# A change to a kernel

A Trainium2 kernel in Tile for eight cores. Each change is traced through the code before it is run; then its result is given, and at the end why.

## The inputs

From the reference program:

~~~python
kernel_name = 'mk_prb_d1_jaxref_r8_5b882e'
~~~

The reference program's inputs, by name, type and shape, before any split over the cores:

~~~text
L0_attn_x: bfloat16 [16, 256, 128]
L0_attn_Wq: bfloat16 [128, 128]
L0_attn_bq: bfloat16 [128]
L0_attn_Wk: bfloat16 [128, 128]
L0_attn_bk: bfloat16 [128]
L0_attn_Wv: bfloat16 [128, 128]
L0_attn_bv: bfloat16 [128]
L0_attn_Wo: bfloat16 [128, 128]
L0_attn_bo: bfloat16 [128]
L0_attn_phase_modulators: bfloat16 [16, 16]
L0_attn_interference_weights: bfloat16 [16]
L0_ffn_gate_w: bfloat16 [8, 128]
L0_ffn_w1: bfloat16 [8, 128, 512]
L0_ffn_b1: bfloat16 [8, 512]
L0_ffn_w2: bfloat16 [8, 512, 128]
L0_ffn_b2: bfloat16 [8, 128]
~~~

## The kernel

This version passes the check below. Parts that the changes do not touch are left out, as marked.

~~~python
import numpy as np
import concourse.bass as bass
import concourse.tile as tile
from concourse import mybir
from concourse.masks import make_identity
DT = mybir.dt
ALU = mybir.AluOpType
ACT = mybir.ActivationFunctionType
AX = mybir.AxisListType
BF, F32, I32, I16 = DT.bfloat16, DT.float32, DT.int32, DT.int16
ALL = ("core_a", "core_b", "hbm")
NB, SEQ, EMB = 16, 256, 128
NT = NB * SEQ // 128
WL, HD, HPC = 16, 8, 2
NE, DFF, CAP = 8, 512, 640
CB = 8
CT = CB * 2
PIECES = ((0, 0, 2), (0, 2, 8), (1, 0, 8), (0, 8, 16), (1, 8, 14), (1, 14, 16))
SENDS = {3: (0, 8), 4: (8, 14), 5: (14, 16)}
# ... lines 20 to 30 stand in the diff
        self.eng, self.cost, self.t = eng, cost, 0.0
    def __getattr__(self, name):
        call = getattr(self.eng, name)
        def issue(**kw):
            self.t += self.cost(name, kw)
            return call(**kw)
        return issue
def _fast(ap):
    return ap is None or (ap.dtype in (BF, I16) and "PSUM" not in str(ap.space))
def vector_cost(name, kw):
# ... lines 41 to 43 left out
    if name == "reciprocal":
        return 65.0 + 6.25 * n
    ptr = 60.0 if any(not isinstance(kw.get(z), (int, float, type(None))) for z in ("scalar1", "scalar2", "scalar")) else 0.0
    if name == "tensor_copy":
        return 65.0 + (0.53 if kw["in_"].dtype in (BF, I16) else 1.04) * n
# ... lines 49 to 69 left out
def kernel(tc, ins, outs):
    nc = tc.nc
    ins = {k: v[tuple(slice(None) for _ in v.shape)] for k, v in ins.items()}
    V, G = Paced(nc.vector, vector_cost), Paced(nc.gpsimd, pool_cost)
    S, PE = nc.scalar, nc.tensor
    x = ins["L0_attn_x"]
    out = outs[0][:, :, :]
    groups = [list(range(8))]
# ... lines 78 to 88 left out
    ):
        xs = cp.tile([128, NT, EMB], BF, name="xs")
        xv = x.rearrange("b (t p) e -> p (b t) e", p=128)
        wqk = cp.tile([128, 128], BF, name="wqk")
        bqk = cp.tile([128, 1], BF, name="bqk")
        wv = cp.tile([128, HPC * HD], BF, name="wv")
# ... lines 95 to 97 left out
        xo = cp.tile([128, 4, EMB], BF, name="xo")
        gw = cp.tile([NE, EMB], BF, name="gw")
        b1r = cp.tile([32, 128], BF, name="b1r")
        b2r = cp.tile([NE, EMB], BF, name="b2r")
        bvc = cp.tile([128, 1], BF, name="bvc")
        bor = cp.tile([1, EMB], BF, name="bor")
        wo = cp.tile([128, EMB], BF, name="wo")
        w1s = cp.tile([128, NE, DFF], BF, name="w1s")
        w2s = cp.tile([128, NE, 4, EMB], BF, name="w2s")
        ident = cp.tile([128, 128], BF, name="ident")
        v9 = cp.tile([128, NT, HPC, HD + 1], BF, name="v9")
# ... lines 109 to 121 left out
        iw16 = cp.tile([128, WL], F32, name="iw16")
        def rest_of_loads():
            for a, b in ((4, 10), (10, 16), (16, 24), (24, 32)):
                nc.sync.dma_start(out=xs[:, a:b, :], in_=xv[:, a:b, :])
            nc.sync.dma_start(out=gw[:], in_=ins["L0_ffn_gate_w"])
            nc.sync.dma_start(out=b1r[:], in_=ins["L0_ffn_b1"].rearrange("e (j f) -> (e j) f", f=128))
            nc.sync.dma_start(out=b2r[:], in_=ins["L0_ffn_b2"])
            nc.sync.dma_start(out=bvc[:], in_=ins["L0_attn_bv"].unsqueeze(1))
            nc.sync.dma_start(out=bor[:], in_=ins["L0_attn_bo"].unsqueeze(0))
            nc.sync.dma_start(out=wo[:], in_=ins["L0_attn_Wo"])
            nc.sync.dma_start(out=w1s[:], in_=ins["L0_ffn_w1"].rearrange("e d f -> d e f"))
            for e in range(NE):
                nc.sync.dma_start(out=w2s[:, e], in_=ins["L0_ffn_w2"][e].rearrange("(j p) d -> p j d", p=128))
        def constants():
            nc.sync.dma_start(out=xs[:, 0:4, :], in_=xv[:, 0:4, :])
            nc.scalar.dma_start(out=pm[:], in_=ins["L0_attn_phase_modulators"].unsqueeze(0).broadcast_to([128, WL, HPC]))
            for j, nm in enumerate(("L0_attn_Wq", "L0_attn_Wk")):
                nc.sync.dma_start(out=wst[:, j], in_=ins[nm])
            nc.vector.memset(warm[:], 0.0)
            S.activation(out=warm[:], in_=warm[:], func=ACT.Sin)
            nc.vector.memset(bqk[:], 0.0)
            for j, nm in enumerate(("L0_attn_bq", "L0_attn_bk")):
                for h in range(HPC):
                    nc.sync.dma_start(out=bqk[64 * j + 32 * h : 64 * j + 32 * h + HD, :],
                                      in_=ins[nm][h * HD : (h + 1) * HD].unsqueeze(1))
            nc.sync.dma_start(out=wv[:], in_=ins["L0_attn_Wv"])
            nc.sync.dma_start(out=iwb[:], in_=ins["L0_attn_interference_weights"].unsqueeze(0).broadcast_to([128, WL]))
            nc.gpsimd.memset(wqk[:], 0.0)
            make_identity(nc, ident[:])
            G.tensor_copy(out=pmf[:].rearrange("p (h w) -> p w h", h=HPC), in_=pm[:])
            G.tensor_scalar(out=ki[:], in0=pmf[:], scalar1=float(1 / np.pi), scalar2=None, op0=ALU.mult)
            G.tensor_copy(out=kf[:], in_=ki[:])
            for c in (3.140625, float(np.pi - 3.140625)):
                G.tensor_scalar(out=k2[:], in0=kf[:], scalar1=c, scalar2=None, op0=ALU.mult)
                G.tensor_tensor(out=pmf[:], in0=pmf[:], in1=k2[:], op=ALU.subtract)
            S.activation(out=sn[:], in_=pmf[:], func=ACT.Sin)
            S.activation(out=warm[:], in_=warm[:], func=ACT.Exp)
            for j in range(2):
                G.tensor_copy(out=wqk[:, 64 * j : 64 * j + 64].rearrange("p (h c) -> p h c", h=2)[:, :, 0:HD],
                              in_=wst[:, j].rearrange("p (h d) -> p h d", h=HPC))
            G.tensor_tensor(out=sn[:], in0=sn[:], in1=sn[:], op=ALU.mult)
            G.tensor_scalar(out=scl[:], in0=sn[:], scalar1=-SCALE, scalar2=SCALE, op0=ALU.mult, op1=ALU.add)
            G.tensor_scalar(out=scb[:], in0=scl[:], scalar1=float(128.0 / np.log(2.0)), scalar2=None, op0=ALU.mult)
            nc.gpsimd.memset(v9[:], 1.0)
            nc.gpsimd.memset(hsel[:], 0.0)
            for h in range(HPC):
                nc.gpsimd.memset(hsel[32 * h : 32 * h + 32, h : h + 1], 1.0)
            G.tensor_scalar(out=iw16[:], in0=iwb[:], scalar1=1.0 / WL, scalar2=None, op0=ALU.mult)
        def ln_stats(src, n, tag):
# ... lines 171 to 176 stand in the diff
            V.tensor_tensor(out=df[:], in0=st[:, :, 1], in1=st[:, :, 4], op=ALU.subtract)
            vs = wp.tile([128, n], F32, name="vs" + tag)
            V.tensor_tensor(out=vs[:], in0=st[:, :, 2], in1=st[:, :, 5], op=ALU.add)
            V.tensor_tensor(out=df[:], in0=df[:], in1=df[:], op=ALU.mult)
            V.scalar_tensor_tensor(out=vs[:], in0=df[:], scalar=32.0, in1=vs[:], op0=ALU.mult, op1=ALU.add)
            V.tensor_scalar(out=vs[:], in0=vs[:], scalar1=1.0 / 128, scalar2=1e-5, op0=ALU.mult, op1=ALU.add)
            yi = wp.tile([128, n], I32, name="yi" + tag)
            V.tensor_scalar(out=yi[:], in0=vs[:].bitcast(I32), scalar1=1, scalar2=None, op0=ALU.arith_shift_right)
            V.tensor_scalar(out=yi[:], in0=yi[:], scalar1=-1.0, scalar2=float(0x5F3759DF), op0=ALU.mult, op1=ALU.add)
            rs = wp.tile([128, n], F32, name="rs" + tag)
            y = yi[:].bitcast(F32)
            for it in range(3):
                t = wp.tile([128, n], F32, name="nt" + tag)
                V.scalar_tensor_tensor(out=t[:], in0=y, scalar=-0.5, in1=y, op0=ALU.mult, op1=ALU.mult)
                V.tensor_tensor(out=t[:], in0=t[:], in1=vs[:], op=ALU.mult)
                V.scalar_tensor_tensor(out=rs[:], in0=t[:], scalar=1.5, in1=y, op0=ALU.add, op1=ALU.mult)
# ... lines 193 to 247 stand in the diff
            sq = wp.tile([64, 2, 512], BF, name="ge")
            V.tensor_tensor(out=sq[:, 0], in0=qT[:, cols], in1=qT[:, cols], op=ALU.mult)
            V.tensor_tensor(out=sq[:, 1], in0=kT[:, cols], in1=kT[:, cols], op=ALU.mult)
            pn = ps_m.tile([128, 4, 2, HPC], F32, name="mm")
            for t in range(4):
                for j in range(2):
                    PE.matmul(pn[:, t, j], lhsT=sq[:, j, 128 * t : 128 * t + 128], rhs=hsel[:], start=True, stop=True)
            yield
            V.tensor_copy(out=nrm[:, g : g + 4], in_=pn[:])
        def check_range():
            nb16 = cp.tile([128, NT * 2 * HPC], BF, name="nb16")
            V.tensor_scalar(out=nb16[:], in0=nrm[:].rearrange("p t j h -> p (t j h)"), scalar1=1.01, scalar2=None, op0=ALU.mult)
            pn = ps_m.tile([128, 128], BF, name="mm")
            PE.transpose(pn[:], nb16[:], ident[:])
            nmx = cp.tile([128, 1], BF, name="nmx")
            V.tensor_reduce(out=nmx[:], in_=pn[:], axis=AX.X, op=ALU.max)
            pr1 = ps_m.tile([1, 128], BF, name="mm")
            PE.transpose(pr1[:], nmx[:], ident[:])
            bm = cp.tile([1, NB, 2, HPC], F32, name="bm")
            pv4 = pr1[:].rearrange("p (b t j) -> p b t j", b=NB, t=2)
            row = cp.tile([1, NB, 2, 2 * HPC], F32, name="nrow")
            V.tensor_copy(out=row[:], in_=pv4)
            V.tensor_tensor(out=bm[:].rearrange("p b j h -> p b (j h)"), in0=row[:, :, 0], in1=row[:, :, 1], op=ALU.max)
            bp = cp.tile([1, NB, HPC], F32, name="bp")
            V.tensor_tensor(out=bp[:], in0=bm[:, :, 0], in1=bm[:, :, 1], op=ALU.mult)
            ok = cp.tile([1, NB, HPC], F32, name="okr")
            V.tensor_scalar(out=ok[:], in0=bp[:], scalar1=(SMAX / SCALE) ** 2, scalar2=None, op0=ALU.is_le)
            okm = cp.tile([1, 1], F32, name="okm")
# ... lines 276 to 299 stand in the diff
            onesb = cp.tile([128, 128], BF, name="onesb")
            nc.gpsimd.memset(onesb[:], 1.0)
            tri = cp.tile([128, 128], BF, name="tri")
            nc.gpsimd.memset(tri[:], 1.0)
            nc.gpsimd.affine_select(out=tri[:], in_=tri[:], compare_op=ALU.is_ge, fill=0.0, base=0,
                            pattern=[[1, 128]], channel_multiplier=-1)
            lt = cp.tile([128, 8, 8], F32, name="lt")
            nc.gpsimd.memset(lt[:], 1.0)
            nc.gpsimd.affine_select(out=lt[:], in_=lt[:], compare_op=ALU.is_gt, fill=0.0, base=0,
                            pattern=[[1, 8], [-1, 8]], channel_multiplier=0)
            sel = cp.tile([128, 8], F32, name="sel")
            G.tensor_copy(out=sel[:].unsqueeze(1), in_=lt[:, bass.ds(pid, 1), :])
            ewt = cp.tile([128, NE], F32, name="ewt")
# ... lines 313 to 319 stand in the diff
                                scalar2=nm[:, t : t + 1], op0=ALU.mult, op1=ALU.add)
            yield
            for g in range(0, NT, 8):
                two = norms(g), norms(g + 4)
                for z in two:
                    next(z)
                yield
                for z in two:
                    next(z, None)
            yield
            check_range()
            yield
            pg = ps_m.tile([128, 512], BF, name="mm")
            PE.transpose(pg[:, 0:NE], gw[:], ident[0:NE, 0:NE])
            PE.transpose(pg[:, 128:160], b1r[:], ident[0:32, 0:32])
            gT = cp.tile([128, NE], BF, name="gT")
            V.tensor_copy(out=gT[:], in_=pg[:, 0:NE])
            b1s = cp.tile([128, 32], F32, name="b1s")
            V.tensor_copy(out=b1s[:], in_=pg[:, 128:160])
            pt = ps_m.tile([128, 512], BF, name="mm")
            for t in range(4):
                PE.transpose(pt[:, 128 * t : 128 * t + 128], xo[:, t, :], ident[:])
            xoT = cp.tile([128, 512], BF, name="xoT")
            V.tensor_copy(out=xoT[:], in_=pt[:])
            pt2 = ps_m.tile([128, 512], BF, name="mm")
            for t in range(4):
                PE.transpose(pt2[:, 128 * t : 128 * t + 128], xno[:, t, :], ident[:])
            xnoT = cp.tile([128, 512], BF, name="xnoT")
            V.tensor_copy(out=xnoT[:], in_=pt2[:])
            yield
            pl = ps_m.tile([128, 5, NE], F32, name="mm")
            for t in range(4):
                PE.matmul(pl[:, t], lhsT=xoT[:, 128 * t : 128 * t + 128], rhs=gT[:], start=True, stop=True)
            PE.matmul(pl[:, 4], lhsT=onesb[:], rhs=gT[:], start=True, stop=True)
            gs = cp.tile([128, NE], F32, name="gs")
            V.tensor_scalar(out=gs[:], in0=pl[:, 4], scalar1=-0.5, scalar2=None, op0=ALU.mult)
            lgt = cp.tile([128, 4, NE], F32, name="lgt")
            for t in range(4):
                V.scalar_tensor_tensor(out=lgt[:, t], in0=gs[:], scalar=sm[:, t : t + 1], in1=pl[:, t], op0=ALU.mult, op1=ALU.add)
            V.tensor_tensor(out=lgt[:], in0=lgt[:], in1=rs[:].unsqueeze(2).broadcast_to([128, 4, NE]), op=ALU.mult)
            mx = cp.tile([128, 4], F32, name="mx")
            V.tensor_reduce(out=mx[:], in_=lgt[:], axis=AX.X, op=ALU.max)
            V.tensor_tensor(out=lgt[:], in0=lgt[:], in1=mx[:].unsqueeze(2).broadcast_to([128, 4, NE]), op=ALU.subtract)
            mk = cp.tile([128, 4, NE], F32, name="mk")
            V.scalar_tensor_tensor(out=mk[:], in0=lgt[:], scalar=0.0, in1=ewt[:].unsqueeze(1).broadcast_to([128, 4, NE]),
                                   op0=ALU.is_equal, op1=ALU.mult)
            fm = cp.tile([128, 4], F32, name="fm")
            V.tensor_reduce(out=fm[:], in_=mk[:], axis=AX.X, op=ALU.max)
            mkb = cp.tile([128, 4, NE], BF, name="mkb")
            V.tensor_tensor(out=mkb[:], in0=mk[:], in1=fm[:].unsqueeze(2).broadcast_to([128, 4, NE]), op=ALU.is_equal)
            for _ in range(2):
                yield
            ex = cp.tile([128, 4, NE], F32, name="ex")
            S.activation(out=ex[:], in_=lgt[:], func=ACT.Exp)
            zz = cp.tile([128, 4], F32, name="zz")
            V.tensor_reduce(out=zz[:], in_=ex[:], axis=AX.X, op=ALU.add)
            pr = cp.tile([128, 4], F32, name="pr")
            V.reciprocal(out=pr[:], in_=zz[:])
            yield
            pc = ps_m.tile([128, 5, NE], F32, name="mm")
            for t in range(4):
                PE.matmul(pc[:, 4], lhsT=onesb[:], rhs=mkb[:, t], start=(t == 0), stop=(t == 3))
            for t in range(4):
                for t2 in range(t + 1):
                    PE.matmul(pc[:, t], lhsT=(tri if t2 == t else onesb)[:], rhs=mkb[:, t2], start=(t2 == 0), stop=(t2 == t))
            V.tensor_copy(out=cnt[:, 0:NE], in_=pc[:, 4])
            rk = cp.tile([128, 4, NE], F32, name="rk")
            V.tensor_copy(out=rk[:], in_=pc[:, 0:4])
            cnt_all = cp.tile([128, 8, NE + 1], F32, name="cnt_all")
            with tc.collective(replica_groups=groups, shared_outs=[cnt_all[:]], sems=1) as cc:
                inc = cc.remote_dma_broadcast_einops(cnt_all[:], cnt[:], remote_sem=cc.sems[0], repeat="R p f -> S p R f")
                cc.wait_inc(cc.sems[0], inc, acquire=[cnt_all[:]])
            yield
            off = cp.tile([128, 8, NE], F32, name="off")
            for _ in range(3):
                yield
            V.tensor_reduce(out=flag[:], in_=cnt_all[0:1, :, NE], axis=AX.X, op=ALU.max)
            V.tensor_tensor(out=off[:], in0=cnt_all[:, :, 0:NE], in1=sel[:].unsqueeze(2).broadcast_to([128, 8, NE]), op=ALU.mult)
            offs = cp.tile([128, NE], F32, name="offs")
            V.tensor_reduce(out=offs[:], in_=off[:].rearrange("p r e -> p e r"), axis=AX.X, op=ALU.add)
            V.tensor_tensor(out=rk[:], in0=rk[:], in1=offs[:].unsqueeze(1).broadcast_to([128, 4, NE]), op=ALU.add)
            gate = cp.tile([128, 4, NE], F32, name="gate")
            V.scalar_tensor_tensor(out=gate[:], in0=rk[:], scalar=CAP + 0.5, in1=mkb[:], op0=ALU.is_lt, op1=ALU.mult)
            V.tensor_tensor(out=gate[:], in0=gate[:], in1=pr[:].unsqueeze(2).broadcast_to([128, 4, NE]), op=ALU.mult)
            bvr = cp.tile([128, 128], BF, name="bvr")
            V.tensor_scalar(out=bvr[:], in0=onesb[:], scalar1=bvc[:], scalar2=None, op0=ALU.mult)
            pb = ps_m.tile([128, 2, EMB], F32, name="mm")
            PE.matmul(pb[:, 0], lhsT=bvr[:], rhs=wo[:], start=True, stop=True)
            PE.matmul(pb[:, 1], lhsT=onesb[0:1, :], rhs=bor[:], start=True, stop=True)
            crow = cp.tile([128, EMB], F32, name="crow")
            V.tensor_scalar(out=crow[:], in0=pb[:, 0], scalar1=siw[:], scalar2=None, op0=ALU.mult)
            V.tensor_tensor(out=crow[:], in0=crow[:], in1=pb[:, 1], op=ALU.add)
            acc = cp.tile([128, 4, EMB], F32, name="macc")
            G.tensor_tensor(out=acc[:], in0=xo[:], in1=crow[:].unsqueeze(1).broadcast_to([128, 4, EMB]), op=ALU.add)
# ... lines 414 to 439 stand in the diff
            yield
        comb = cp.tile([128, NT, HPC, HD], BF, name="comb")
        ov = out.rearrange("b (t p) e -> p (b t) e", p=128)
        bav = base_all[:].rearrange("p r t e -> p (r t) e")
        def finish(b0, b1):
# ... lines 445 to 482 stand in the diff
        making = [0] * len(PIECES)
        held = 0
        cur, act = 0, 0.0
        def choose():
            t = max(V.t, G.t, act)
            for i in range(max(cur, 1), min(cur + 2, len(PIECES))):
                h, b0, b1 = PIECES[i]
                nw = CB // (b1 - b0)
                if not all((h, b) in traced for b in range(b0, b1)) or hi[i] - lo[i] < (4 if nw > 1 else 2) * nw:
                    continue
                need = 3.0 * nw * (b1 - b0) * 2 * SEQ + MARGIN
                if i > cur or t + need < act + (hi[i] - lo[i] - 1 - nw) * unit[i]:
                    return i, nw
            return None
        def offload():
            nonlocal held
            todo = []
            def start():
                nonlocal held
                if not todo:
                    pick = choose() if held < 2 else None
                    if pick is None:
                        return None
                    i, nw = pick
                    h, b0, b1 = PIECES[i]
                    nb = b1 - b0
                    hi[i] -= nw
                    making[i] += 1
                    held += 1
                    E = eo.tile([128, CB, 2, SEQ], BF, name="Eo")
                    ws = list(range(hi[i], hi[i] + nw))
                    item = [i, ws, E, nw * nb]
                    if nw == 1:
                        parts = [[(c, ws[0], c, nb // 2)] for c in (0, nb // 2)]
# ... lines 517 to 523 stand in the diff
                    col = h * WL + w
# ... lines 525 to 555 stand in the diff
                          start=(k0 + z == 0), stop=(k0 + z == WL - 1))
        def piece_done(i, accp):
            nonlocal fit
            h, b0, b1 = PIECES[i]
            V.tensor_copy(out=comb[:, 2 * b0 : 2 * b1, h, :], in_=accp.rearrange("p (t d) -> p t d", d=HD))
# ... lines 561 to 567 stand in the diff
            nb = b1 - b0
            n2 = 2 * nb
            gsz = min(8, 512 // (n2 * 9))
            accp = ps_a.tile([128, CT * HD], F32, name="accp")[:, 0 : n2 * HD]
# ... lines 572 to 581 stand in the diff
                    else:
                        pv = ps_pv.tile([128, gn * n2, HD + 1], F32, name="pv")
                    group.clear()
                group.append(w)
                for b in range(nb):
                    for qt in range(2):
# ... lines 588 to 609 stand in the diff
                    w = lo[cur]
                    lo[cur] += 1
                    E = ep.tile([128, CB, 2, SEQ], BF, name="E")
                    S.activation(out=E[:, 0:nb], in_=s_ap, func=ACT.Exp, scale=scl[:, h * WL + w : h * WL + w + 1])
                    V.t, G.t = max(V.t, act), max(G.t, act)
# ... lines 615 to 622 stand in the diff
                while ready[cur] and (ready[cur][0][0] + MARGIN < act or lo[cur] == hi[cur]):
                    _, ws, E = ready[cur].pop(0)
                    held -= 1
# ... lines 626 to 636 stand in the diff
                zs = cp.tile([128, HPC, 2, SEQ], F32, name="w2s")
                zqk = cp.tile([HD, HPC, 2, SEQ], BF, name="w1s")
                sb, ac = {}, {}
                for h in range(HPC):
                    zq, zk = zqk[:, h, 0], zqk[:, h, 1]
                    V.tensor_copy(out=zq, in_=qT[32 * h : 32 * h + HD, bass.ds(b * SEQ, SEQ)])
                    V.tensor_copy(out=zk, in_=kT[32 * h : 32 * h + HD, bass.ds(b * SEQ, SEQ)])
                    for qt in range(2):
                        ps = ps_s.tile([128, 2, SEQ], F32, name="ps")
                        PE.matmul(ps[:, 0], lhsT=zq[:, 128 * qt : 128 * qt + 128], rhs=zk, start=True, stop=True)
                        sb[h, qt] = zs[:, h, qt]
                        V.tensor_copy(out=sb[h, qt], in_=ps[:, 0])
                        ac[h, qt] = cp.tile([128, HD], F32, name=f"za{h}{qt}")
                        nc.vector.memset(ac[h, qt][:], 0.0)
                with tc.For_i(0, WL, 1) as w:
                    for h in range(HPC):
                        for qt in range(2):
                            def zt(name, dt=F32, n=SEQ):
                                return wp.tile([128, n], dt, name=name)
                            t, u, kq = zt("ge"), zt("ht0"), zt("ht1", I32)
                            V.tensor_scalar(out=t[:], in0=sb[h, qt], scalar1=scl[:, bass.ds(w + h * WL, 1)], scalar2=None, op0=ALU.mult)
# ... lines 658 to 662 left out
                            for c in (6.28125, float(2 * np.pi - 6.28125)):
                                V.scalar_tensor_tensor(out=u[:], in0=kf2[:], scalar=-c, in1=u[:], op0=ALU.mult, op1=ALU.add)
                            S.activation(out=u[:], in_=u[:], func=ACT.Sin, scale=0.5)
                            V.tensor_tensor(out=u[:], in0=u[:], in1=u[:], op=ALU.mult)
                            V.tensor_scalar(out=u[:], in0=u[:], scalar1=-2.0, scalar2=1.0, op0=ALU.mult, op1=ALU.add)
                            V.tensor_tensor(out=t[:], in0=t[:], in1=u[:], op=ALU.mult)
                            mxw = zt("r", F32, 1)
                            V.tensor_reduce(out=mxw[:], in_=t[:], axis=AX.X, op=ALU.max)
                            V.tensor_scalar(out=mxw[:], in0=mxw[:], scalar1=-1.0, scalar2=None, op0=ALU.mult)
                            e = zt("ht3", BF)
                            S.activation(out=e[:], in_=t[:], func=ACT.Exp, bias=mxw[:])
                            pe2 = ps_m.tile([128, 2, 128], BF, name="mm")
                            for kt in range(2):
                                PE.transpose(pe2[:, kt], e[:, 128 * kt : 128 * kt + 128], ident[:])
                            eT = wp.tile([128, 2, 128], BF, name="p0")
                            V.tensor_copy(out=eT[:], in_=pe2[:])
                            pvz = ps_pv.tile([128, HD + 1], F32, name="pv")
                            for kt in range(2):
                                PE.matmul(pvz[:], lhsT=eT[:, kt], rhs=v9[:, bass.ds(b * 2 + kt, 1), h, :], start=(kt == 0), stop=(kt == 1))
                            rz = zt("r", F32, 1)
                            V.reciprocal(out=rz[:], in_=pvz[:, HD : HD + 1])
                            V.tensor_tensor(out=rz[:], in0=rz[:], in1=iw16[:, bass.ds(w, 1)], op=ALU.mult)
                            V.scalar_tensor_tensor(out=ac[h, qt][:], in0=pvz[:, 0:HD], scalar=rz[:], in1=ac[h, qt][:],
# ... lines 686 to 692 left out
~~~

## The check

Each version is built for the chip and then run in the instruction-level simulator with its race detector on. The run must end, and the outputs must be finite and agree with the reference within bounds. A version can fail by a data race, a semaphore race, a deadlock, NaN or inf, wrong values, a read of memory that it has not written, or a refusal by the build. The simulator fills memory that was never written with NaN and refuses most reads of bytes that still belong to an earlier tile. Tile gives a tile its slot at its first write; tiles of one tag take their slots in the order in which the code first writes them, while other ready work may be reordered; a deadlock over slots is found when the kernel is built.

## Change 1, to the kernel above

~~~diff
--- before.py
+++ after.py
@@ -20,11 +20,16 @@
 SCALE = 1.0 / float(np.sqrt(HD))
 SMAX = 72.0
 KERR = 2.7e-18 * 1000000.0
-PUMP = {0: (0, 1, 3, 5, 8, 10, 12), 1: (0, 2, 4, 6, 8), 2: (1, 3, 5, 7)}
+SIDE = {
+    (0, 0): "L4 A4 A8 A12", (0, 1): "P0", (0, 2): "Q0", (0, 6): "B4", (0, 7): "X4 B8", (0, 8): "C4 X8", (0, 9): "D4 C8 B12",
+    (0, 10): "D8 X12", (0, 11): "C12", (0, 12): "D12",
+    (1, 0): "P4 L16", (1, 1): "Q4 P8 M16", (1, 2): "Q8 P12 A16", (1, 3): "Q12 B16 A20", (1, 4): "X16", (1, 5): "C16 B20 A24",
+    (1, 6): "D16 X20", (1, 7): "C20 B24 A28", (1, 8): "D20 X24", (1, 9): "C24 B28", (1, 10): "D24 X28", (1, 11): "C28",
+    (1, 12): "D28",
+    (2, 1): "P16", (2, 2): "Q16 P20", (2, 3): "Q20 P24", (2, 4): "Q24 P28", (2, 5): "Q28",
+}
 KR, KA, KB = 128.05771367, 2.38083855e-3, 0.47034186e-5
-DEFER = 4
-HASTE = 30
-AHEAD = 3000.0
+AHEAD = 0.0
 MARGIN = 2500.0
 class Paced:
     def __init__(self, eng, cost):
@@ -171,6 +176,7 @@
             st = wp.tile([128, n, 6], F32, name="st" + tag)
             for t in range(n):
                 V.bn_stats(out=st[:, t, :], in_=src[:, t, :])
+            yield
             sm = wp.tile([128, n], F32, name="sm" + tag)
             V.tensor_tensor(out=sm[:], in0=st[:, :, 1], in1=st[:, :, 4], op=ALU.add)
             df = wp.tile([128, n], F32, name="df" + tag)
@@ -193,55 +199,82 @@
                 y = rs[:]
             nm = wp.tile([128, n], F32, name="nm" + tag)
             V.scalar_tensor_tensor(out=nm[:], in0=sm[:], scalar=-0.5, in1=rs[:], op0=ALU.mult, op1=ALU.mult)
-            return sm, rs, nm
+            yield sm, rs, nm
+        traced = set()
         qT = cp.tile([64, NT * 128], BF, name="qT")
         kT = cp.tile([64, NT * 128], BF, name="kT")
         ssb = {}
         traced = set()
-        def scores(g, h, first=False):
+        st = {}
+        def scores(g, h):
+            st["ps", g] = []
             for b in (g // 2, g // 2 + 1):
-                key = (h, b // CB)
-                if key not in ssb:
-                    ssb[key] = sp.tile([128, CB, 2, SEQ], F32, name="s")
                 ps = ps_s.tile([128, 2, SEQ], F32, name="ps")
                 for kt in range(2):
                     PE.matmul(ps[:, kt], lhsT=kT[32 * h : 32 * h + HD, (2 * b + kt) * 128 : (2 * b + kt + 1) * 128],
                               rhs=qT[32 * h : 32 * h + HD, b * SEQ : (b + 1) * SEQ], start=True, stop=True)
+                st["ps", g].append(ps)
+        def scores_out(g, h, first=False):
+            for b, ps in zip((g // 2, g // 2 + 1), st["ps", g]):
+                key = (h, b // CB)
+                if key not in ssb:
+                    ssb[key] = sp.tile([128, CB, 2, SEQ], F32, name="s")
                 if first:
                     V.tensor_copy(out=ssb[key][:, b % CB, 0], in_=ps[:, 0])
                     S.copy(out=ssb[key][:, b % CB, 1], in_=ps[:, 1])
                 else:
                     V.tensor_copy(out=ssb[key][:, b % CB], in_=ps[:])
                 traced.add((h, b))
-        def qkv(g, rs, nm, i0, first=False):
-            xn = wp.tile([128, 4, EMB], BF, name="xn")
-            for t in range(4):
-                i = i0 + t
-                if first and t % 2:
-                    S.activation(out=xn[:, t, :], in_=xs[:, g + t, :], func=ACT.Identity, scale=rs[:, i : i + 1],
-                                 bias=nm[:, i : i + 1])
-                else:
-                    (V if first else G).tensor_scalar(out=xn[:, t, :], in0=xs[:, g + t, :], scalar1=rs[:, i : i + 1],
-                                                      scalar2=nm[:, i : i + 1], op0=ALU.mult, op1=ALU.add)
-            pt = ps_m.tile([128, 512], BF, name="mm")
-            for t in range(4):
-                PE.transpose(pt[:, 128 * t : 128 * t + 128], xn[:, t, :], ident[:])
-            xnT = wp.tile([128, 512], BF, name="xnT")
-            V.tensor_copy(out=xnT[:], in_=pt[:])
-            pq = ps_m.tile([128, 512], F32, name="mm")
-            PE.matmul(pq[:], lhsT=wqk[:], rhs=xnT[:], start=True, stop=True)
-            for o in ((0, 256), (256, 512)) if first else ((0, 512),):
-                cols = slice(g * 128 + o[0], g * 128 + o[1])
-                V.tensor_scalar(out=qT[:, cols], in0=pq[0:64, o[0] : o[1]], scalar1=bqk[0:64, :], scalar2=None, op0=ALU.add)
-                if first:
-                    S.activation(out=kT[:, cols], in_=pq[64:128, o[0] : o[1]], func=ACT.Identity, bias=bqk[64:128, :])
-                else:
-                    V.tensor_scalar(out=kT[:, cols], in0=pq[64:128, :], scalar1=bqk[64:128, :], scalar2=None, op0=ALU.add)
-            scores(g, 0, first)
-            pvv = ps_m.tile([128, 4, HPC, HD], F32, name="mm")
-            for t in range(4):
-                PE.matmul(pvv[:, t], lhsT=xnT[:, t * 128 : (t + 1) * 128], rhs=wv[:], start=True, stop=True)
-            V.tensor_copy(out=v9[:, g : g + 4, :, 0:HD], in_=pvv[:])
+        def stage(kind, g, first=False):
+            if kind == "L":
+                n = {0: 4, 4: 12, 16: 16}[g]
+                it = ln_stats(xs[:, g : g + n, :], n, f"_{g}")
+                st["ln"] = it if g == 16 else list(it)[-1]
+                st["g0"] = g
+                if g == 16:
+                    next(it)
+            elif kind == "M":
+                st["ln"] = list(st["ln"])[-1]
+            elif kind == "A":
+                _, rs, nm = st["ln"]
+                xn = st["xn", g] = wp.tile([128, 4, EMB], BF, name="xn")
+                for t in range(4):
+                    i = g - st["g0"] + t
+                    if first and t % 2:
+                        S.activation(out=xn[:, t, :], in_=xs[:, g + t, :], func=ACT.Identity, scale=rs[:, i : i + 1],
+                                     bias=nm[:, i : i + 1])
+                    else:
+                        (V if first else G).tensor_scalar(out=xn[:, t, :], in0=xs[:, g + t, :], scalar1=rs[:, i : i + 1],
+                                                          scalar2=nm[:, i : i + 1], op0=ALU.mult, op1=ALU.add)
+            elif kind == "B":
+                pt = st["pt", g] = ps_m.tile([128, 512], BF, name="mm")
+                for t in range(4):
+                    PE.transpose(pt[:, 128 * t : 128 * t + 128], st["xn", g][:, t, :], ident[:])
+            elif kind == "X":
+                xnT = st["xnT", g] = wp.tile([128, 512], BF, name="xnT")
+                V.tensor_copy(out=xnT[:], in_=st["pt", g][:])
+                pq = st["pq", g] = ps_m.tile([128, 512], F32, name="mm")
+                PE.matmul(pq[:], lhsT=wqk[:], rhs=xnT[:], start=True, stop=True)
+            elif kind == "C":
+                pq = st["pq", g]
+                for o in ((0, 256), (256, 512)) if first else ((0, 512),):
+                    cols = slice(g * 128 + o[0], g * 128 + o[1])
+                    V.tensor_scalar(out=qT[:, cols], in0=pq[0:64, o[0] : o[1]], scalar1=bqk[0:64, :], scalar2=None, op0=ALU.add)
+                    if first:
+                        S.activation(out=kT[:, cols], in_=pq[64:128, o[0] : o[1]], func=ACT.Identity, bias=bqk[64:128, :])
+                    else:
+                        V.tensor_scalar(out=kT[:, cols], in0=pq[64:128, :], scalar1=bqk[64:128, :], scalar2=None, op0=ALU.add)
+                scores(g, 0)
+                pvv = st["pvv", g] = ps_m.tile([128, 4, HPC, HD], F32, name="mm")
+                for t in range(4):
+                    PE.matmul(pvv[:, t], lhsT=st["xnT", g][:, t * 128 : (t + 1) * 128], rhs=wv[:], start=True, stop=True)
+            elif kind == "D":
+                scores_out(g, 0, first)
+                V.tensor_copy(out=v9[:, g : g + 4, :, 0:HD], in_=st["pvv", g][:])
+            elif kind == "P":
+                scores(g, 1)
+            elif kind == "Q":
+                scores_out(g, 1)
         nrm = cp.tile([128, NT, 2, HPC], F32, name="nrm")
         def norms(g):
             cols = slice(g * 128, g * 128 + 512)
@@ -276,24 +309,6 @@
             V.tensor_reduce(out=okm[:], in_=ok[:].rearrange("p b h -> p (b h)"), axis=AX.X, op=ALU.min)
             nc.vector.memset(cnt[:, NE : NE + 1], 0.0)
             V.tensor_scalar(out=cnt[0:1, NE : NE + 1], in0=okm[:], scalar1=-1.0, scalar2=1.0, op0=ALU.mult, op1=ALU.add)
-        def prologue():
-            _, rs, nm = ln_stats(xs[:, 4:16, :], 12, "_b")
-            yield
-            for g in (4, 8, 12):
-                qkv(g, rs, nm, g - 4)
-                yield
-            for g in (0, 4, 8):
-                scores(g, 1)
-                yield
-            scores(12, 1)
-            _, rs, nm = ln_stats(xs[:, 16:32, :], 16, "_c")
-            yield
-            for g in (16, 20, 24, 28):
-                qkv(g, rs, nm, g - 16)
-                yield
-            for g in (16, 20, 24, 28):
-                scores(g, 1)
-                yield
         base = cp.tile([128, 4, EMB], BF, name="base")
         base_all = cp.tile([128, 8, 4, EMB], BF, name="base_all")
         def moe():
@@ -313,7 +328,7 @@
             nc.gpsimd.iota(ewt[:], pattern=[[-1, NE]], base=NE, channel_multiplier=0, allow_small_or_imprecise_dtypes=True)
             siw = cp.tile([128, 1], F32, name="siw")
             V.tensor_reduce(out=siw[:], in_=iw16[:], axis=AX.X, op=ALU.add)
-            sm, rs, nm = ln_stats(xo[:], 4, "_o")
+            sm, rs, nm = list(ln_stats(xo[:], 4, "_o"))[-1]
             xno = wp.tile([128, 4, EMB], BF, name="xn")
             for t in range(4):
                 G.tensor_scalar(out=xno[:, t, :], in0=xo[:, t, :], scalar1=rs[:, t : t + 1],
@@ -414,26 +429,35 @@
             yield
             for e in range(NE):
                 hts = []
-                for j in range(4):
+                def hidden(j):
                     ph = ps_m.tile([128, 512], F32, name="mm")
                     PE.matmul(ph[:], lhsT=w1s[:, e, 128 * j : 128 * j + 128], rhs=xnoT[:], start=True, stop=True)
+                    return j, ph
+                def relu(j, ph):
                     ht = wp.tile([128, 512], BF, name=f"ht{j}")
                     V.tensor_scalar(out=ht[:], in0=ph[:], scalar1=b1s[:, 4 * e + j : 4 * e + j + 1], scalar2=0.0,
                                     op0=ALU.add, op1=ALU.max)
                     hts.append(ht)
-                    if j == 1:
-                        yield
+                two = [hidden(0), hidden(1)]
                 yield
+                for z in two:
+                    relu(*z)
+                two = [hidden(2), hidden(3)]
+                yield
+                for z in two:
+                    relu(*z)
                 py = ps_m.tile([128, 4, EMB], F32, name="mm")
-                PE.matmul(py[:], lhsT=ident[0:NE, e : e + 1].broadcast_to([NE, 128]), rhs=b2r[:].unsqueeze(1).broadcast_to([NE, 4, EMB]), start=True, stop=False)
+                PE.matmul(py[:], lhsT=ident[0:NE, e : e + 1].broadcast_to([NE, 128]),
+                          rhs=b2r[:].unsqueeze(1).broadcast_to([NE, 4, EMB]), start=True, stop=False)
                 for t in range(4):
                     for j in range(4):
                         PE.matmul(py[:, t], lhsT=hts[j][:, 128 * t : 128 * t + 128], rhs=w2s[:, e, j], start=False,
                                   stop=(t == 3 and j == 3))
+                yield
                 ge = wp.tile([128, 4, EMB], F32, name="ge")
                 V.tensor_tensor(out=ge[:], in0=py[:], in1=gate[:, :, e : e + 1].broadcast_to([128, 4, EMB]), op=ALU.mult)
                 G.tensor_tensor(out=(base if e == NE - 1 else acc)[:], in0=ge[:], in1=acc[:], op=ALU.add)
-                yield
+            yield
             with tc.collective(replica_groups=groups, shared_outs=[base_all[:]], sems=1) as cc:
                 inc = cc.remote_dma_broadcast_einops(base_all[:], base[:], remote_sem=cc.sems[0], repeat="R p t f -> S p R t f")
                 cc.wait_inc(cc.sems[0], inc, acquire=[base_all[:]])
@@ -445,38 +469,50 @@
             n = 2 * (b1 - b0)
             cTA = cp.tile([128, 2, CT * 128], BF, name="xs")
             cT, cA = cTA[0:16, 0, 0 : n * 128], cTA[:, 1, 0 : n * 128]
-            for g in range(0, n, 4):
-                pt = ps_m.tile([16, 512], BF, name="mm")
-                for t in range(4):
-                    PE.transpose(pt[:, 128 * t : 128 * t + 128], comb[:, 2 * b0 + g + t].rearrange("p h d -> p (h d)"), ident[:])
-                V.tensor_copy(out=cT[:, g * 128 : (g + 4) * 128], in_=pt[:])
+            pts = []
+            for g in range(0, n + 4, 4):
+                if g < n:
+                    pt = ps_m.tile([16, 512], BF, name="mm")
+                    for t in range(4):
+                        PE.transpose(pt[:, 128 * t : 128 * t + 128], comb[:, 2 * b0 + g + t].rearrange("p h d -> p (h d)"), ident[:])
+                    pts.append((g, pt))
+                if g:
+                    g2, pt = pts.pop(0)
+                    V.tensor_copy(out=cT[:, g2 * 128 : (g2 + 4) * 128], in_=pt[:])
+                    yield
             with tc.collective(replica_groups=groups, shared_outs=[cA], sems=1) as cc:
                 inc = cc.remote_dma_broadcast_einops(cA, cT, remote_sem=cc.sems[0], repeat="R p f -> S (R p) f")
                 cc.wait_inc(cc.sems[0], inc, acquire=[cA])
-            for _ in range(4):
+            for _ in range(5):
                 yield
             for _ in mit:
                 pass
-            for g in range(0, n, 4):
-                po = ps_m.tile([128, 4, EMB], F32, name="mm")
-                for t in range(4):
-                    PE.matmul(po[:, t], lhsT=cA[:, (g + t) * 128 : (g + t + 1) * 128], rhs=wo[:], start=True, stop=True)
-                ot = wp.tile([128, 4, EMB], BF, name="ot")
-                V.tensor_tensor(out=ot[:], in0=po[:], in1=bav[:, 2 * b0 + g : 2 * b0 + g + 4, :], op=ALU.add)
-                nc.sync.dma_start(out=ov[:, 2 * b0 + g : 2 * b0 + g + 4, :], in_=ot[:])
-                yield
+            pos = []
+            for g in range(0, n + 4, 4):
+                if g < n:
+                    po = ps_m.tile([128, 4, EMB], F32, name="mm")
+                    for t in range(4):
+                        PE.matmul(po[:, t], lhsT=cA[:, (g + t) * 128 : (g + t + 1) * 128], rhs=wo[:], start=True, stop=True)
+                    pos.append((g, po))
+                if g:
+                    g2, po = pos.pop(0)
+                    ot = wp.tile([128, 4, EMB], BF, name="ot")
+                    V.tensor_tensor(out=ot[:], in0=po[:], in1=bav[:, 2 * b0 + g2 : 2 * b0 + g2 + 4, :], op=ALU.add)
+                    nc.sync.dma_start(out=ov[:, 2 * b0 + g2 : 2 * b0 + g2 + 4, :], in_=ot[:])
+                    yield
         ET = mybir.EngineType
         with tc.manual_schedule(engines={ET.DVE, ET.Pool, ET.Activation, ET.PE, ET.SP}):
             constants()
-            _, rs0, nm0 = ln_stats(xs[:, 0:4, :], 4, "_a")
+            stage("L", 0)
             rest_of_loads()
-            qkv(0, rs0, nm0, 0, True)
+            for kind in "ABXCD":
+                stage(kind, 0, True)
             pid = nc.gpsimd.partition_id()
             for w in range(WL):
                 G.tensor_scalar(out=idw[:, w], in0=ident[:], scalar1=iw16[:, w : w + 1], scalar2=0.0, op0=ALU.mult, op1=ALU.add)
             nc.gpsimd.dma_start(out=xo[:], in_=x[bass.ds(pid * 2, 2), :, :].rearrange("b (t p) e -> p (b t) e", p=128))
         tc.no_sync_barrier()
-        pit, mit, fit = prologue(), moe(), iter(())
+        mit, fit = moe(), iter(())
         unit = [187.0 + 0.833 * (b1 - b0) * 2 * SEQ for _, b0, b1 in PIECES]
         lo, hi = [0] * len(PIECES), [WL] * len(PIECES)
         ready = [[] for _ in PIECES]
@@ -517,7 +553,9 @@
                     else:
                         parts = [[(z * nb, ws[z], 0, nb) for z in range(a, a + nw // 2)] for a in (0, nw // 2)]
                     todo.extend((item, half, half is parts[-1]) for half in parts)
-                (i, ws, E, _), half, last = todo.pop(0)
+                item, half, last = todo.pop(0)
+                i, ws, E, _ = item
+                G.t = max(G.t, V.t - 4000.0)
                 h, b0, b1 = PIECES[i]
                 for c, w, b, k in half:
                     o = b0 % CB + b
@@ -525,31 +563,46 @@
                     G.tensor_scalar(out=E[:, c : c + k].bitcast(I16), in0=ssb[(h, b0 // CB)][:, o : o + k],
                                     scalar1=scb[:, col : col + 1], scalar2=127.0 * 128.0, op0=ALU.mult, op1=ALU.add)
                 c0, c1 = half[0][0], half[-1][0] + half[-1][3]
-                return i, ws, E, c1 - c0, E[:, c0:c1].bitcast(I16), last
-            nxt = None
+                return item, c1 - c0, E[:, c0:c1].bitcast(I16), last, G.t
+            nxt, old = None, None
             while True:
                 nxt = nxt or start()
-                if nxt is None:
+                if nxt is None and old is None:
                     yield False
                     continue
-                i, ws, E, hb, n, last = nxt
-                m = xw.tile([128, CB // 2, 2, SEQ], I16, name="m")[:, 0:hb]
-                t = xw.tile([128, CB // 2, 2, SEQ], BF, name="t")[:, 0:hb]
-                g = xw.tile([128, CB // 2, 2, SEQ], BF, name="g")[:, 0:hb]
-                V.tensor_scalar(out=m, in0=n, scalar1=127, scalar2=None, op0=ALU.bitwise_and)
-                (G if G.t < V.t else V).tensor_scalar(out=t, in0=m, scalar1=1.0, scalar2=-KR, op0=ALU.mult, op1=ALU.add)
-                (G if G.t < V.t + 2000.0 else V).tensor_scalar(out=g, in0=m, scalar1=KB, scalar2=KA, op0=ALU.mult, op1=ALU.add)
-                yield True
-                nxt = start()
-                V.tensor_tensor(out=t, in0=t, in1=m, op=ALU.mult)
-                yield True
-                V.tensor_tensor(out=t, in0=t, in1=g, op=ALU.mult)
-                yield True
-                V.tensor_tensor(out=n, in0=n, in1=t, op=ALU.add)
-                if last:
-                    making[i] -= 1
-                    ready[i].append((max(V.t, G.t), ws, E))
-                yield True
+                new = None
+                if nxt is not None:
+                    item, hb, n, last, nfin = nxt
+                    m = xw.tile([128, CB // 2, 2, SEQ], I16, name="m")[:, 0:hb]
+                    t = xw.tile([128, CB // 2, 2, SEQ], BF, name="t")[:, 0:hb]
+                    g = xw.tile([128, CB // 2, 2, SEQ], BF, name="g")[:, 0:hb]
+                    V.t = max(V.t, nfin)
+                    V.tensor_scalar(out=m, in0=n, scalar1=127, scalar2=None, op0=ALU.bitwise_and)
+                    G.t = max(G.t, V.t)
+                    et = G if G.t < V.t + 500.0 else V
+                    et.tensor_scalar(out=t, in0=m, scalar1=1.0, scalar2=-KR, op0=ALU.mult, op1=ALU.add)
+                    tfin = et.t
+                    eg = G if G.t < V.t + 4000.0 else V
+                    eg.tensor_scalar(out=g, in0=m, scalar1=KB, scalar2=KA, op0=ALU.mult, op1=ALU.add)
+                    new = item, n, m, t, g, last, tfin, eg.t
+                    nxt = start()
+                    yield True
+                if old is not None:
+                    item, n, m, t, g, last, _, gfin = old
+                    V.t = max(V.t, gfin)
+                    V.tensor_tensor(out=t, in0=t, in1=g, op=ALU.mult)
+                    yield True
+                    V.tensor_tensor(out=n, in0=n, in1=t, op=ALU.add)
+                    if last:
+                        making[item[0]] -= 1
+                        ready[item[0]].append((V.t, item[1], item[2]))
+                    yield True
+                if new is not None:
+                    item, n, m, t, g, last, tfin, _ = new
+                    V.t = max(V.t, tfin)
+                    V.tensor_tensor(out=t, in0=t, in1=m, op=ALU.mult)
+                    yield True
+                old = new
         def accumulate(accp, p, ws, n2, k0):
             for z, w in enumerate(ws):
                 PE.matmul(accp, lhsT=idw[:, w], rhs=p[:, z * n2 : (z + 1) * n2].rearrange("p t d -> p (t d)"),
@@ -561,7 +614,9 @@
             if i in SENDS:
                 fit = finish(*SENDS[i])
                 next(fit)
-        later, steps, pv, npv = [], 0, None, 0
+        norms_due, sums, pv, npv = [], [], None, 0
+        order = tc.manual_schedule(engines={ET.DVE, ET.Pool, ET.Activation, ET.PE})
+        order.__enter__()
         oit = offload()
         V.t = G.t = 0.0
         for cur, (h, b0, b1) in enumerate(PIECES):
@@ -572,10 +627,17 @@
             s_ap = ssb[(h, b0 // CB)][:, b0 % CB : b0 % CB + nb]
             group = []
             def slot(k, w, E):
-                nonlocal pv, npv, steps
+                nonlocal pv, npv
+                for z in SIDE.get((cur, k), "").split():
+                    stage(z[0], int(z[1:]))
+                if (cur, k) >= (1, 13):
+                    next(mit, None)
+                next(fit, None)
                 j = k % gsz
                 gn = min(gsz, WL - (k - j))
                 if j == 0:
+                    while sum(z[1] is not None for z in norms_due) >= 2:
+                        normalise()
                     npv += 1
                     if cur >= 3 and npv % 2:
                         pv = ps_s.tile([128, gn * n2, HD + 1], F32, name="ps")
@@ -588,22 +650,35 @@
                         for kt in range(2):
                             PE.matmul(pv[:, j * n2 + 2 * b + qt], lhsT=E[:, b, kt, 128 * qt : 128 * qt + 128],
                                       rhs=v9[:, 2 * (b0 + b) + kt, h, :], start=(kt == 0), stop=(kt == 1))
+                while sums:
+                    fn, *args = sums.pop(0)
+                    fn(*args)
                 if j == gn - 1:
-                    with tc.high_priority(offset=HASTE):
-                        r = wp.tile([128, 56], F32, name="r")[:, 0 : gn * n2]
-                        V.reciprocal(out=r, in_=pv[:, :, HD])
-                        p = wp.tile([128, 56, HD], BF, name=f"p{npv % 2}")[:, 0 : gn * n2]
-                        V.tensor_tensor(out=p, in0=pv[:, :, 0:HD], in1=r.unsqueeze(2).broadcast_to([128, gn * n2, HD]), op=ALU.mult)
-                    later.append((steps + DEFER, accumulate, (accp, p, list(group), n2, k - j)))
-                steps += 1
-                while later and later[0][0] <= steps:
-                    _, fn, args = later.pop(0)
-                    fn(*args)
-                if k in PUMP.get(cur, ()):
-                    next(pit)
-                elif cur:
-                    next(mit, None)
-                next(fit, None)
+                    norms_due.append((act + 50.0 * n2 + 200.0, pv, gn, n2, accp, list(group), k - j))
+                    if k == WL - 1:
+                        norms_due.append((act, None, cur, accp))
+            def normalise():
+                _, pv, *args = norms_due.pop(0)
+                if pv is None:
+                    sums.append((piece_done, *args))
+                    return
+                gn, n2, accp, ws, k0 = args
+                r = wp.tile([128, 56], F32, name="r")[:, 0 : gn * n2]
+                V.reciprocal(out=r, in_=pv[:, :, HD])
+                p = wp.tile([128, 56, HD], BF, name=f"p{k0 // 3 % 2}")[:, 0 : gn * n2]
+                V.tensor_tensor(out=p, in0=pv[:, :, 0:HD], in1=r.unsqueeze(2).broadcast_to([128, gn * n2, HD]), op=ALU.mult)
+                sums.append((accumulate, accp, p, ws, n2, k0))
+            def pace(until):
+                while True:
+                    if norms_due and norms_due[0][0] <= V.t:
+                        normalise()
+                    elif V.t >= until:
+                        break
+                    elif not next(oit):
+                        if norms_due and norms_due[0][0] <= until:
+                            V.t = norms_due[0][0]
+                        else:
+                            break
             k = 0
             while k < WL:
                 if lo[cur] < hi[cur]:
@@ -615,8 +690,7 @@
                     act += unit[cur]
                     slot(k, w, E)
                     k += 1
-                    while V.t < act + AHEAD and next(oit):
-                        pass
+                    pace(act + AHEAD)
                 else:
                     while not ready[cur]:
                         assert making[cur] and next(oit)
@@ -626,11 +700,15 @@
                     for z, w in enumerate(ws):
                         slot(k, w, E[:, z * nb : (z + 1) * nb])
                         k += 1
-            later.append((steps + DEFER + 1, piece_done, (cur, accp)))
-        for _, fn, args in later:
-            fn(*args)
+        while norms_due or sums:
+            if norms_due:
+                normalise()
+            while sums:
+                fn, *args = sums.pop(0)
+                fn(*args)
         for _ in fit:
             pass
+        order.__exit__(None, None, None)
         fv = nc.values_load(flag[0:1, 0:1], min_val=0, max_val=1)
         with tc.If(fv != 0):
             with tc.For_i(0, NB, 1) as b:
~~~

### Trace

1. Diff, in order.
 - `SIDE` replaces `PUMP`; `DEFER` and `HASTE` go, and `AHEAD` is 0.
 - `ln_stats` becomes a generator (tags `_0`, `_4`, `_16`, `_o`).
 - `scores` splits into PE and copy-out halves (tag `ps`, tile `s`).
 - `qkv` becomes `stage` kinds L, M, A, B, X, C, D, P, Q (tags `xn`, `xnT`, `mm`).
 - `prologue` is removed.
 - `moe`: hidden matmuls go in pairs, with a yield after `py`.
 - `finish`: transposes and projections are pipelined by one.
 - Setup uses `stage`.
 - `offload`: halves are pipelined as old/new (`m`, `t`, `g`, `Eo`).
 - The main loop runs under `manual_schedule` for DVE, Pool, Activation and PE, with `norms_due`, `sums`, `normalise` and `pace`.

2. `ln_stats`. It yields None, then `sm, rs, nm`. `list(it)[-1]` gives the triple. For L16, `next(it)` emits the `bn_stats`, and M16 drains the rest at (1,1), before A16 at (1,2). `i = g - st["g0"]` gives 0, 4, 8 for A4, A8, A12 (g0=4) and 0, 4, 8, 12 for A16 to A28. The inner `st` is local to `ln_stats`, so it does not clash with the dictionary.

3. Is every score written before it is read?
 - Piece 0 needs h=0, b 0..1: D0 in setup.
 - Piece 1 needs b 2..7: D4 (0,9), D8 (0,10), D12 (0,12).
 - Piece 2 needs h=1, b 0..7: Q0 (0,2), Q4, Q8, Q12 by (1,3).
 - Piece 3: D28 at (1,12).
 - Pieces 4 and 5: Q16 to Q28 at (2,2) to (2,5).
 - `choose` also tests `traced`. The `v9` columns come with each D. Every k from 0 to 15 passes through `slot`, ready bursts included, so no stage is skipped.

4. Tile `s`. First writes come as (0,0), (1,0), (0,1), (1,1). The last comes in piece 2, after all of piece 1's reads of (0,0) are emitted, so three slots suffice; the old order likewise first wrote (1,1) in piece 2.

5. Does a stage hold too many PSUM slots?
 - `ps`: each P or C takes two, and a Q or D emits the copies before the next P or C: "Q4 P8", "D4 C8 B12". Two suffice.
 - `mm`: slot 7 leaves pq4, pt8; slot 8 leaves pvv4, pq8; slot 9, after D4, leaves pvv8, pt12. Two live at most. `moe` starts at (1,13), after D28.

6. `xn`: A4, A8, A12 are all emitted at (0,0), while B4 comes at (0,6). With fewer than three slots Pool stalls on A8 or A12 until B4. PE reaches B4 through P0 and the early PVs, none of which needs Pool: piece 0 is never offloaded, because `range(max(cur, 1), ...)` starts at 1. B4 then frees the slot.

7. `offload`. The 8-field tuples match. Arithmetic order per half is mask, t=m-KR, t*m, t*g, n+t, as before. `nxt = start()` cannot exceed `held < 2`. `held -= 1` precedes the PVs, but no `next(oit)` runs until those PVs are emitted. One old and one new half coexist, so `t` and `g` need two slots when V writes them. The `xw` declaration is in the left-out lines.

8. `norms_due`. The entry `(due, pv, gn, n2, accp, ws, k0)` matches `normalise`, and the piece entry `(act, None, cur, accp)` follows its last group, so accumulate precedes `piece_done`. Before a new `pv`, `while sum(...) >= 2` leaves at most one outstanding. From piece 3 on, `npv % 2` alternates pools. In pieces 0 to 2 both come from `ps_pv`: with one slot, PV at k=8 of piece 0 waits for a normalise emitted in the following `pace` (due act+400, unit 1040), and V work before it reads only PE work of earlier stages.

9. `p{k0 // 3 % 2}`: with gsz 3, k0=0,3,..,15 alternate. With gsz 8, k0=0 and 8 both give p0; with gsz 4, 8 and 12 do. Each slot drains `sums`, so the first accumulate is normally emitted before the next p0 write.

10. Can `fit` be overwritten early? `piece_done(3)` runs about (4,1): pace after (4,0) passes due act+1000, since unit is 2746. finish(0,8) has 4+5+4=13 yields; from (4,1) to (5,1) there are about 17 nexts. finish(8,14) has 3+5+3=11, against 15 through (5,15). Piece 4 always leaves one Activation unit, and piece 5 gives away at most 4 of 16. All output DMAs are emitted.

11. `moe` against `finish` on `mm`. Yields: 16 before the experts, 24 in them, 2 after, 42 in all. The calls begin at (1,13): 3+16+16=35 by the end of piece 3, so (4,1) makes the 37th, where e=6 holds `py`. `finish` then adds pt0, pt1; the copy of pt0 needs only pt0. At (4,2) the order is `ge`, hidden 0 and 1, pt2, copy pt1. With three slots pt2 gets pt1's slot once that copy runs, which does not depend on pt2. With two, pt2 waits for relu(0) at (4,3), and PV(4,2) queues behind it; DVE before that relu normally needs no output of PV(4,2).

12. The tight trip is (4,3): with two slots pt3 waits for relu(2) at (4,4), and PV(4,3) closes a group with due act+800. A normalise in that `pace` would block DVE before relu(2). `until` is act+0, so it needs V.t to overshoot by 800 ns. The slot count is in left-out lines, so this is open, and possible only with two.

13. Expert math: `hidden` and `relu` close over the current `e` and run inside its iteration. `py` is one group with a single start, and `ge` is read one yield later on its own tile. `base` is written by Pool before its collective. Engines and dtypes of the operands are unchanged.

14. Weighing. Values, order of first writes and generator counts close. The riskiest new access is pt2/pt3 in `mm` beside the live hidden pair under fixed engine order. It closes through `V.tensor_copy(out=cT[...], in_=pt[:])`, which frees the older pt without waiting for the newer one, if three slots exist. A deadlock over slots is the main alternative; the printed lines do not establish one. Forecast: a pass, with real doubt.

Verdict before the run: it passes the check (chance of passing: 60 in 100).

### Result

The version passed the check.

## Why change 1 passed

A near version deadlocked:

~~~text
concourse.bass_interp.DeadlockException: Deadlock detected!
Tile pv_637 (needed by I-638, InstMatmult from kernel.py::649) is waiting for a slot of tag 'pv' (without tag= or offset=, a tile's tag is its name) of pool 'ps_pv' (bufs=2); all of that tag's slots are held by pv_367, pv_488.
Tile E_770 (needed by I-771, InstActivation from kernel.py::684) is waiting for a slot of tag 'E' (without tag= or offset=, a tile's tag is its name) of pool 'epool' (bufs=3); all of that tag's slots are held by E_612, E_662, E_723.
If the tiles on a line above must be live at the same time, raise bufs= for their tag or give some of them another tag.
[cut]
~~~

From that version to this one:

~~~diff
--- before.py
+++ after.py
@@ -637,4 +637,6 @@
                 gn = min(gsz, WL - (k - j))
                 if j == 0:
+                    while sum(z[1] is not None for z in norms_due) >= 2:
+                        normalise()
                     npv += 1
                     if cur >= 3 and npv % 2:
@@ -668,7 +670,9 @@
                 sums.append((accumulate, accp, p, ws, n2, k0))
             def pace(until):
-                while V.t < until:
+                while True:
                     if norms_due and norms_due[0][0] <= V.t:
                         normalise()
+                    elif V.t >= until:
+                        break
                     elif not next(oit):
                         if norms_due and norms_due[0][0] <= until:
~~~

The place most likely to break is the `pv` accumulator. Under the new `manual_schedule`, PE and DVE run in emission order, while `normalise`, the reader that frees a `pv`, is now deferred through `norms_due`.

The message gives pool `ps_pv` bufs=2. In the near version, `while V.t < until` skipped the loop once DVE's modelled time had passed `until`, so even due entries stayed queued. Nothing at the start of a group forced them out. Its run shows `pv_367` and `pv_488` holding both slots while `pv_637`, needed by I-638, waits.

The rest of the cycle is likely as follows: DVE work ahead of the missing `normalise` needs PE output queued behind I-638. `E_770` waits too, because the PV matmuls that read `E_612`, `E_662` and `E_723` are probably stuck on PE.

Two changes separate this version from the near one; the run makes both at once, and only the first sets a bound. `while sum(z[1] is not None for z in norms_due) >= 2: normalise()` leaves at most one unread `pv` before the next is taken, so the readers of all older ones are already emitted. `pace` now tests due entries before `elif V.t >= until: break`. The bound of two comes from the message; the emission order comes from the code.

On a chip. No chip run of this version is shown, and a pass in the simulator leaves that open.

The trace in hindsight. The forecast was right. Step 8 decided it: it quotes `while sum(...) >= 2` and correctly concludes that at most one `pv` is outstanding. It reasoned "with one slot", a conditional; the message prints two for `ps_pv`. It did not examine the reordered test in `pace`.

Step 14 misplaces the risk in "The riskiest new access is pt2/pt3 in `mm`": the near version deadlocked on `pv`, which step 8 had already closed. Step 13 is false in "`ge` is read one yield later": it is `py` that is read one yield later, while `ge` is written and read between the same two yields.

Recounting confirms the 42 `moe` yields, the 37th call at (4,1), the 13 and 11 `finish` yields, and units 1040 and 2746.

Steps 4 to 7, 11 and 12 turned on buffer counts in left-out lines. The pass settles that no slot deadlock over `mm`, `t`, `g` or `xn` is found at build; it does not reveal those counts.

To carry over. When a change fixes engine order and defers the instruction that frees a rotating PSUM tile, check that the code forces enough of those readers out before each new tile is first written, even when the pacing clock is already past its target.
